# Expert first layer computed by token rows and turned back by transposes inside the main loop, with conditional weight loads and a different register-load call

A Trainium2 kernel in raw Bass, reviewed for correctness before it was run.

## The reference

~~~python
import numpy as np
import jax
import jax.numpy as jnp
def _softmax(x, axis=-1):
    return jax.nn.softmax(x, axis=axis)
def _gelu(x):
    return jax.nn.gelu(x, approximate=True)
def _silu(x):
    return jax.nn.silu(x)
def _sigmoid(x):
    return jax.nn.sigmoid(x)
def _layernorm(x, axis=-1, eps=1e-05):
    m = jnp.mean(x, axis=axis, keepdims=True)
    v = jnp.var(x, axis=axis, keepdims=True)
    return (x - m) / jnp.sqrt(v + eps)
def _scatter_add(tgt, idx, src, axis=0):
    return tgt.at[idx].add(src)
def _segment_sum(src, seg, n):
    return jax.ops.segment_sum(src, seg, n)
kernel_name = 'mk_gnn_ffn_d1_gnn_r8_db353d'
def setup_inputs(seed: int=0):
    np.random.seed(seed)
    _w = jnp.asarray
    def _rec_inputs():
        import jax
        import jax.numpy as jnp
        _gk = jax.random.key(seed)
        x = -0.0002117 + 1 * jax.random.normal(jax.random.fold_in(_gk, 1), (12500, 256), jnp.float32)
        _s = jax.random.randint(jax.random.fold_in(_gk, 2), (100000,), 0, 12500, jnp.int32)
        _d = jax.random.randint(jax.random.fold_in(_gk, 3), (100000,), 0, 12500, jnp.int32)
        _loop = jnp.arange(12500, dtype=jnp.int32)
        src = jnp.concatenate([_s, _d, _loop])
        dst = jnp.concatenate([_d, _s, _loop])
        _o = jnp.argsort(dst, stable=True)
        src = src[_o]
        dst = dst[_o]
        edge_weight = jax.random.uniform(jax.random.fold_in(_gk, 12), (212500,), jnp.float32, 0.0, 1)
        return (x, src, dst, edge_weight)
    x, src, dst, edge_weight = _rec_inputs()
    def _L0_gnn_setup():
        import jax, jax.numpy as jnp
        import numpy as np
        N_NODES = 12500
        key = jax.random.key(seed)
        k1, k2, k3, k4, k5, k6 = jax.random.split(key, 6)
        n, e, d_in, d_out = (N_NODES, 200000, 256, 256)
        features = jax.random.normal(k1, (n, d_in), dtype=jnp.float32)
        edge_src = jax.random.randint(k2, (e,), 0, n, dtype=jnp.int32)
        edge_dst = jax.random.randint(k3, (e,), 0, n, dtype=jnp.int32)
        edge_weight = jax.random.uniform(k4, (e,), dtype=jnp.float32)
        a = 1.0 / np.sqrt(d_out)
        W = jax.random.uniform(k5, (d_out, d_in), dtype=jnp.float32, minval=-a, maxval=a)
        b = jax.random.uniform(k6, (d_out,), dtype=jnp.float32, minval=-a, maxval=a)
        return {'features': features, 'edge_src': edge_src, 'edge_dst': edge_dst, 'edge_weight': edge_weight, 'W': W, 'b': b}
    _L0_gnn_all = _L0_gnn_setup()
    _L0_gnn_in = {k: v for k, v in _L0_gnn_all.items() if k in ('W', 'b')}
    del _L0_gnn_all
    def _L0_ffn_setup():
        import math
        import jax, jax.numpy as jnp
        import numpy as np
        CAPACITY_FACTOR = 1.25
        key = jax.random.key(seed)
        ks = jax.random.split(key, 5)
        B, L, D, F, E = (8, 1024, 256, 1024, 8)
        h = jax.random.normal(ks[0], (B, L, D), dtype=jnp.float32)
        gate_w = jax.random.normal(ks[1], (D, E), dtype=jnp.float32) * 0.02
        gate_b = jnp.zeros((E,), dtype=jnp.float32)
        w1 = jax.random.normal(ks[2], (E, D, F), dtype=jnp.float32) * (1.0 / math.sqrt(D))
        b1 = jnp.zeros((E, F), dtype=jnp.float32)
        w2 = jax.random.normal(ks[3], (E, F, D), dtype=jnp.float32) * (1.0 / math.sqrt(F))
        b2 = jnp.zeros((E, D), dtype=jnp.float32)
        return {'h': h, 'gate_w': gate_w, 'gate_b': gate_b, 'w1': w1, 'b1': b1, 'w2': w2, 'b2': b2}
    _L0_ffn_all = _L0_ffn_setup()
    _L0_ffn_in = {k: v for k, v in _L0_ffn_all.items() if k in ('gate_w', 'gate_b', 'w1', 'b1', 'w2', 'b2')}
    del _L0_ffn_all
    return {'x': x, 'src': src, 'dst': dst, 'edge_weight': edge_weight, 'L0_gnn_W': _L0_gnn_in['W'], 'L0_gnn_b': _L0_gnn_in['b'], 'L0_ffn_gate_w': _L0_ffn_in['gate_w'], 'L0_ffn_gate_b': _L0_ffn_in['gate_b'], 'L0_ffn_w1': _L0_ffn_in['w1'], 'L0_ffn_b1': _L0_ffn_in['b1'], 'L0_ffn_w2': _L0_ffn_in['w2'], 'L0_ffn_b2': _L0_ffn_in['b2']}
def reference(x, src, dst, edge_weight, L0_gnn_W, L0_gnn_b, L0_ffn_gate_w, L0_ffn_gate_b, L0_ffn_w1, L0_ffn_b1, L0_ffn_w2, L0_ffn_b2):
    import jax
    import jax.numpy as jnp
    def _L0_gnn_ref(features, edge_src, edge_dst, edge_weight, W, b):
        import jax, jax.numpy as jnp
        import numpy as np
        N_NODES = 12500
        msgs = features[edge_src] * edge_weight[:, None]
        agg = jax.ops.segment_sum(msgs, edge_dst, num_segments=N_NODES)
        return agg @ W.T + b
    def _L0_ffn_ref(h, gate_w, gate_b, w1, b1, w2, b2):
        import math
        import jax, jax.numpy as jnp
        import numpy as np
        CAPACITY_FACTOR = 1.25
        B, L, D = h.shape
        E = gate_w.shape[1]
        T = B * L
        C = max(1, math.ceil(CAPACITY_FACTOR * T / E))
        x = h.reshape(T, D)
        logits = x @ gate_w + gate_b
        probs = jax.nn.softmax(logits, axis=-1)
        idx = jnp.argmax(probs, axis=-1)
        prb = jnp.take_along_axis(probs, idx[:, None], axis=1)[:, 0]
        one_hot = jax.nn.one_hot(idx, E, dtype=jnp.float32)
        pos = (jnp.cumsum(one_hot, axis=0) * one_hot).sum(-1).astype(jnp.int32) - 1
        kept = pos < C
        pos_safe = jnp.where(kept, pos, C)
        buf = jnp.zeros((E, C, D), dtype=h.dtype).at[idx, pos_safe].set(x, mode='drop')
        hmid = jax.nn.relu(jnp.einsum('ecd,edf->ecf', buf, w1) + b1[:, None, :])
        ybuf = jnp.einsum('ecf,efd->ecd', hmid, w2) + b2[:, None, :]
        pos_g = jnp.minimum(pos, C - 1)
        y_tok = ybuf[idx, pos_g] * (prb * kept)[:, None]
        y = y_tok.reshape(B, L, D)
        y = jnp.nan_to_num(y, nan=0.0, posinf=10000.0, neginf=-10000.0)
        return y
    x = x + _L0_gnn_ref(_layernorm(x, axis=-1), src, dst, edge_weight, L0_gnn_W, L0_gnn_b)
    x = x + _L0_ffn_ref(_layernorm(x, axis=-1)[None], L0_ffn_gate_w, L0_ffn_gate_b, L0_ffn_w1, L0_ffn_b1, L0_ffn_w2, L0_ffn_b2)[0]
    return x
_drawn_inputs = setup_inputs
def setup_inputs(seed=0):
    import zlib
    import numpy as np
    out = dict(_drawn_inputs(seed))
    spreads = {'L0_ffn_gate_b': (0.0, 0.1), 'L0_ffn_b1': (0.0, 0.8), 'L0_ffn_b2': (0.0, 0.724)}
    factors = {}
    for name, (base, spread) in spreads.items():
        noise = np.random.default_rng([zlib.crc32(name.encode()), seed]).standard_normal(out[name].shape)
        drawn = base * np.exp(spread * noise) if base else spread * noise
        out[name] = jnp.asarray(drawn.astype(out[name].dtype))
    for name, factor in factors.items():
        out[name] = (out[name] * factor).astype(out[name].dtype)
    return out
~~~

## The kernel before

This version passed the check below.

Parts that the change does not touch are left out, as marked.

~~~python
from contextlib import ExitStack
import concourse.bass as bass
from concourse import mybir
P = 128
ALU = mybir.AluOpType
ACT = mybir.ActivationFunctionType
F32 = mybir.dt.float32
I32 = mybir.dt.int32
AX_X = mybir.AxisListType.X
QWIN = 32
TWIN = 96
CAPACITY_FACTOR = 1.25
EPS = 1e-5
FLT_MAX = 3.4028234663852886e38
RAW_GROUPS = 12
LN_TILES = 4
LN_BUFS = 5
LAG_TILES = 14
HOLD = 7
AHEAD = 3
ROW = 260
X_NMR, X_RSTD, X_GAIN, X_ID = 256, 257, 258, 259
NOBODY = 1 << 20
RING = 4
PADS = 384
GWIN = 197
BIG = 1e5
POOL_LAG = 4
ROWS_LAG = 5
XBUFS = 4
FLAG_AT = 6
DVE_ZERO = 11000
C_IDENT, C_TRI, C_IOTA = 0, 128, 256
C_RANK, C_QROW, C_TIE, C_PMOD, C_PID, C_ALL = 456, 464, 472, 480, 481, 482
# ... lines 35 to 54 left out
def schedule_of(tiles, experts, tokens):
# ... lines 56 to 74 left out
    def once(kind, v):
        if (kind, v) not in done:
            done.add((kind, v))
            events.append((kind, v))
    def plan(v, t):
        events.append(("plan", v))
        queue.append((v, t))
    moments = scaled = 0
    for t in range(-2, thirds):
# ... lines 84 to 104 left out
        for v, at in queue:
            if at + ROWS_LAG <= t:
                once("hl", v)
        if stage[4] is not None:
            events.append(("rb", stage[4]))
        if stage[2] is not None:
            events.append(("tn", stage[2]))
        if stage[3] is not None:
            events.append(("ra", stage[3]))
        if stage[1] is not None:
            events.append(("x2", stage[1]))
        part = pending.pop(0) if pending else None
        if part:
            events.append(part)
        if stage[3] is not None:
            events.append(("rk", stage[3]))
        if stage[2] is not None:
            events.append(("lg", stage[2]))
        if not pending and queue and queue[0][1] + HOLD <= t + 1:
            v, _ = queue.pop(0)
            pending += [("l1", v), ("l2", v)]
        coming = pending[0][1] if pending and pending[0][0] == "l1" else None
        if coming is not None:
            once("hl", coming)
            once("hn", coming)
        events.append(("turn", t))
        events.append(("add", t))
        if part and part[0] == "l2":
            events.append(("z", part[1]))
        if stage[0] is not None:
            events.append(("gnn", stage[0]))
        for v in plan_at.get(t, ()):
            plan(v, t)
        if coming is not None:
            once("tf", coming)
    a, b, c = tiles - 2, tiles - 1, tiles - 3
    def rest():
        if not pending and queue:
            v, _ = queue.pop(0)
            pending.extend([("l1", v), ("l2", v)])
        if pending:
            kind, v = pending.pop(0)
            if kind == "l1":
                for do in ("hl", "hn", "tf"):
                    once(do, v)
# ... lines 150 to 160 left out
    for t in (thirds, thirds + 1):
        for v in plan_at.get(t, ()):
            plan(v, t)
    rest()
    events += [("lg", a), ("x2", b), ("ra", a), ("rk", a)]
# ... lines 166 to 170 left out
    def plan_last():
        nonlocal planned
        if planned < visits:
            plan(planned, None)
            done.add(("hl", planned))
            planned += 1
    for _ in range(AHEAD):
        plan_last()
    while pending or queue:
        rest()
        if events[-1][0] == "l1":
            plan_last()
    order, seen, first, second, rows = [], set(), [], [], []
    for event in events:
        order.append(event)
        seen.add(event)
        if event[0] == "plan":
            first.append(event[1])
            second.append(event[1])
            if event[1] >= full:
                rows.append(event[1])
        for kind, waiting, last in (("wa", first, "l1"), ("wb", second, "z")):
            for v in list(waiting):
                if v < 2 or (last, v - 2) in seen:
                    order.append((kind, v))
                    seen.add((kind, v))
                    waiting.remove(v)
        for v in list(rows):
            if ("wb", max(v - 2, full - 1)) in seen:
                order.append(("hl", v))
                rows.remove(v)
    assert not first and not second and not rows
    return dict(events=order, full=full, visits=visits, batches=batches, after=after)
def gnn_moe_kernel(nc, x, src_t, dst_t, w_t, w_gnn, b_gnn, gate_w, gate_b, wfirst, wsecond, consts, pads, out,
                   sizes, F):
    N, D = x.shape
    E8 = gate_w.shape[2]
    FC = F // P
    KD = D // P
    HALF = FC // 2
    NT, G, SUBS, NC, QUEUE, QUARTERS = (sizes[q] for q in ("tiles", "group", "subs", "columns", "queue", "quarters"))
    T = 3 * NT
    COLS = NT * G
    OFF = [0, SUBS[0], SUBS[0] + SUBS[1]]
    QOFF = [[OFF[q] + sum(QUARTERS[q][:h]) for h in range(4)] for q in range(3)]
    LAST_ROWS = N - (NT - 1) * P
    CAP = capacity_of(N, E8)
    WINDOWS = NC // GWIN
    RAW = 3 * RAW_GROUPS
    PLAN = schedule_of(NT, E8, N)
    EVENTS, V, FULL, BATCHES, AFTER = (PLAN[q] for q in ("events", "visits", "full", "batches", "after"))
    OWN = {v: min(v, NT - 1) for v in range(V)}
    SEEN0 = E8 * QUEUE + P
    ROWS = SEEN0 + PADS
    W1 = KD * F + FC
    W2 = FC * D + D
    assert max(V - NT, 0) * D + (V - FULL) * ROW <= RING * SUBS[0] * D
    assert D == 2 * P and E8 == 8 and LAST_ROWS > 0 and NC * KD >= NT * D and V - NT <= G
    ln_dram = nc.dram_tensor("normed", (N, D), F32).ap()
    hbuf = nc.dram_tensor("rows_by_expert", (ROWS, ROW), F32).ap()
    with ExitStack() as ctx:
        def sb(name, shape, dt=F32):
            return ctx.enter_context(nc.sbuf_tensor(name, shape, dt))
        def sem(name):
            return ctx.enter_context(nc.semaphore(name))
        aggT = sb("aggT", [P, NC, KD])
# ... lines 237 to 240 left out
        onehot = sb("onehot", [P, RING * SUBS[0], QWIN])
        wsl = sb("wsl", [P, 2, W1 + W2])
        cst = sb("cst", [P, C_ALL])
        ones = sb("ones", [P, P])
# ... lines 245 to 251 left out
        ints = sb("ints", [33, max(4 * V, T)], I32)
        plan_i, base_i = ints[0:1, 0:4 * V], ints[32:33, 0:T]
        offs = sb("offs", [P, NT, 3])
        shift = sb("shift", [P, 2, TWIN])
# ... lines 256 to 270 left out
        hf = sb("hf", [P, D])
        hTf = sb("hTf", [P, KD, P])
        hmid = sb("hmid", [P, FC, P])
        tbuf = sb("tbuf", [P, D])
        ids = sb("ids", [P, V], I32)
# ... lines 276 to 278 left out
        ps = ctx.enter_context(nc.psum_tensor("ps", [P, 8, 512], F32))
        X2, TR, IN, H, Y = 2, 3, 4, 5, 7
        ident = cst[:, C_IDENT:C_IDENT + P]
        tri = cst[:, C_TRI:C_TRI + P]
        iota = cst[:, C_IOTA:C_IOTA + 200]
        rank8 = cst[:, C_RANK:C_RANK + E8]
        qrow = cst[:, C_QROW:C_QROW + E8]
        pmod = cst[:, C_PMOD:C_PMOD + 1]
        pid = cst[:, C_PID:C_PID + 1]
        node_cols = aggT[:, :, :].rearrange("p c k -> p (c k)")
        def w1_at(b):
            return wsl[:, b, 0:KD * F].rearrange("p (k f) -> p k f", k=KD)
        def b1_at(b):
            return wsl[:, b, KD * F:W1]
        def w2_at(b):
            return wsl[:, b, W1:W1 + FC * D].rearrange("p (c d) -> p c d", c=FC)
        def b2_at(b):
            return wsl[:, b, W1 + FC * D:W1 + W2]
        def hps(c):
            return ps[:, H + c // HALF, (c % HALF) * P:(c % HALF + 1) * P]
        def result(v):
            if v < NT:
                return node_cols[:, v * D:(v + 1) * D]
            return msg[:, v - NT, :]
        ring = msg[:, :, :].rearrange("p j d -> p (j d)")
        def rows_at(v):
            if v < FULL:
                return hin[:, v % 2, :]
            start = max(V - NT, 0) * D + (v - FULL) * ROW
            return ring[:, start:start + ROW]
        def rows_sem(v):
            return s_hin[v % 2] if v < FULL else s_last[v - FULL]
        def rows_used(v):
            return 16 * (v // 2 + 1) if v < FULL else 16
        space = wsl[:, :, :].rearrange("p a b -> p (a b)")
        def ln_buf(u):
            return space[:, u * LN_TILES * D:(u + 1) * LN_TILES * D].rearrange("p (t d) -> p t d", d=D)
# ... lines 316 to 327 left out
        g_col = space[:, at + 2 * G:at + 3 * G].bitcast(I32)
        assert at + 3 * G <= 2 * (W1 + W2) and G * GWIN <= LN_BUFS * LN_TILES * D
        g_hot = space[:, 0:G * GWIN].rearrange("p (j c) -> p j c", c=GWIN)
        s_const, s_dst, s_wgt, s_memset, s_zero, s_pre, s_prepe, s_flag = (
            sem(q) for q in ("s_const", "s_dst", "s_wgt", "s_memset", "s_zero", "s_pre", "s_prepe", "s_flag"))
        s_src = [sem(f"s_src{u}") for u in range(2)]
        s_gate = sem("s_gate")
        s_dlink, s_general = sem("s_dlink"), sem("s_general")
        s_lnx = [sem(f"s_lnx{u}") for u in range(LN_BUFS)]
        s_lnst = [sem(f"s_lnst{u}") for u in range(LN_BUFS)]
        s_lnmv, s_lnsd, s_lnsc, s_lny = sem("s_lnmv"), sem("s_lnsd"), sem("s_lnsc"), sem("s_lny")
        s_msg = [sem(f"s_msg{u}") for u in range(RING)]
        s_rawmv, s_rawsd, s_rawsc, s_norm = sem("s_rawmv"), sem("s_rawsd"), sem("s_rawsc"), sem("s_norm")
        s_onehot, s_shift = sem("s_onehot"), sem("s_shift")
        s_mm = [sem(f"s_mm{u}") for u in range(RING)]
        s_pair, s_turned, s_added = sem("s_pair"), sem("s_turned"), sem("s_added")
        s_xt = [sem(f"s_xt{u}") for u in range(XBUFS)]
        s_n1, s_x2, s_mv, s_sd, s_stat, s_h, s_tr, s_hTs, s_log, s_ls, s_exp, s_choice, s_rank, s_route = (
            sem(q) for q in ("s_n1", "s_x2", "s_mv", "s_sd", "s_stat", "s_h", "s_tr", "s_hTs", "s_log", "s_ls", "s_exp", "s_choice",
                             "s_rank", "s_route"))
        s_scat = [sem(f"s_scat{u}") for u in range(2)]
        s_padrow, s_pads = sem("s_padrow"), sem("s_pads")
        s_plan = sem("s_plan")
        s_hin = [sem(f"s_hin{b}") for b in range(2)]
        s_last = [sem(f"s_last{b}") for b in range(V - FULL)]
        s_w1 = [sem(f"s_w1_{b}") for b in range(2)]
        s_w2 = [sem(f"s_w2_{b}") for b in range(2)]
        s_hf, s_ft, s_hTf, s_l1, s_relu, s_l2, s_z, s_out = (
            sem(q) for q in ("s_hf", "s_ft", "s_hTf", "s_l1", "s_relu", "s_l2", "s_z", "s_out"))
        s_redo, s_redope = sem("s_redo"), sem("s_redope")
        g_col_s, g_msg, g_onehot, g_mm, g_dve = (sem(q) for q in ("g_col", "g_msg", "g_onehot", "g_mm", "g_dve"))
        r_in, r_act, r_pe, r_dve, r_out, r_go = (
            sem(q) for q in ("r_in", "r_act", "r_pe", "r_dve", "r_out", "r_go"))
        s_held = {q: sem("s_held_" + q) for q in ("sp", "act", "pe", "dve", "pool")}
        def hold(eng, name, semaphore, value):
            eng.wait_ge(semaphore, value)
            if not isinstance(value, int):
                eng.sem_inc(s_held[name], 1)
        class Links:
            def __init__(self, eng, semaphore):
                self.eng, self.semaphore, self.n = eng, semaphore, 0
            def mark(self, instruction):
                instruction.then_inc(self.semaphore, 1)
                self.n += 1
            def wait(self):
# ... lines 373 to 376 left out
        def rows_of(n):
            return LAST_ROWS if n == NT - 1 else P
        def third(t):
            g, q = divmod(t, 3)
            return g, q, t % RING, (t % RING) * SUBS[0]
        def arrived(t):
            return 16 * sum(SUBS[k % 3] for k in range(t % RING, t + 1, RING))
        def summed(t):
            return 4 * (t // RING + 1)
        def ln_tiles(b):
            return LN_TILES if b < BATCHES - 1 else -(-(N - b * P * LN_TILES) // P)
        def ln_rows(b, t):
            return P if b < BATCHES - 1 else min(P, N - b * P * LN_TILES - t * P)
        def ln_parts(b):
            return 1 if b < BATCHES - 1 else ln_tiles(b)
# ... lines 392 to 402 left out
        def all_normed(eng):
            for u in range(LN_BUFS):
                eng.wait_ge(s_lnst[u], ln_count(BATCHES - 1, u))
        def scattered(eng, n):
            eng.wait_ge(s_scat[n % 2], 16 * (n // 2 + 1))
        def scattered_to(eng, n):
            scattered(eng, n - 1)
            scattered(eng, n)
        def weights_used(v):
            return 16 * (v // 2 + 1)
        LINKS_REDO = 10
        block = ctx.enter_context(nc.Block())
        @block.sync
        def _(sp):
# ... lines 417 to 431 left out
                    scattered(sp, n - XBUFS)
                sp.dma_start(xrow[0:r, n % XBUFS, 0:D], x[n * P:n * P + r, :]).then_inc(s_xt[n % XBUFS], 16)
            for b in range(LN_BUFS):
                load_batch(b)
            for dst, source in ((wg_sb[:, :, :], w_gnn), (gw_sb[:, :, :], gate_w),
                                (bg_sb[:, :], b_gnn.partition_broadcast(P)),
                                (gb_sb[:, :], gate_b.partition_broadcast(P)), (hbuf[0:P, :], pads[0:P, :])):
                sp.dma_start(dst, source).then_inc(s_gate, 16)
            for b in range(LN_BUFS, BATCHES):
                load_batch(b)
            sp.wait_ge(s_memset, 1)
            load_x(0)
            load_x(1)
            sp.wait_ge(s_flag, 1)
            all_normed(sp)
            def rows(v):
                sp.wait_ge(s_plan, v + 1)
                row = sp.snap(sp.value_load(plan_i[0:1, 4 * v + 1:4 * v + 2], min_val=0, max_val=ROWS - P))
                if v < FULL:
                    scattered_to(sp, AFTER[v])
                else:
                    scattered_to(sp, NT - 1)
                    sp.wait_ge(s_pads, 16 * E8)
                    sp.wait_ge(s_gate, 80)
                if v >= FULL:
                    sp.wait_ge(s_n1, NT)
                elif v >= 2:
                    sp.wait_ge(s_z, v - 1)
                sp.dma_start(rows_at(v), hbuf[bass.ds(row, P), :]).then_inc(rows_sem(v), 16)
            def weights(v, signal, to, source):
                expert = sp.snap(sp.value_load(plan_i[0:1, 4 * v:4 * v + 1], min_val=0, max_val=E8 - 1))
                keep = sp.value_load(plan_i[0:1, 4 * v + 2:4 * v + 3], min_val=0, max_val=1)
                with sp.If(keep < 1):
                    sp.dma_start(to, source[bass.ds(expert, 1)].rearrange("e p c -> p (e c)")).then_inc(signal, 16)
                with sp.Else():
                    sp.sem_inc(signal, 16)
            def weights1(v):
                sp.wait_ge(s_plan, v + 1)
                if v >= 2:
                    sp.wait_ge(s_relu, 2 * (v - 1))
                weights(v, s_w1[v % 2], wsl[:, v % 2, 0:W1], wfirst)
            def weights2(v):
                sp.wait_ge(s_plan, v + 1)
                if v >= 2:
                    sp.wait_ge(s_z, v - 1)
                weights(v, s_w2[v % 2], wsl[:, v % 2, W1:W1 + W2], wsecond)
            def pad_queues():
                sp.wait_ge(s_padrow, 1)
                for e in range(E8):
                    row = sp.snap(sp.value_load(pad_i[0:1, e:e + 1], min_val=0, max_val=ROWS - PADS))
                    scattered_to(sp, NT - 3)
                    sp.dma_start(hbuf[bass.ds(row, PADS), :], pads).then_inc(s_pads, 16)
            for kind, *key in EVENTS:
                if kind == "rb" and key[0] + 2 < NT:
                    load_x(key[0] + 2)
                elif kind == "hl":
                    rows(key[0])
                elif kind == "wa":
                    weights1(key[0])
                elif kind == "wb":
                    weights2(key[0])
# ... lines 493 to 495 left out
            sp.wait_ge(s_redo, 2)
            redo = sp.value_load(flag_i[0:1, 1:2], min_val=0, max_val=1)
            with sp.If(redo >= 1):
                with sp.Fori(0, V) as v:
                    expert = sp.value_load(plan_i[0:1, bass.ds(v * 4, 1)], min_val=0, max_val=E8 - 1)
                    expert = sp.snap(expert)
                    hold(sp, "sp", r_go, v + 1)
                    for to, source in ((wsl[:, 0, 0:W1], wfirst), (wsl[:, 0, W1:W1 + W2], wsecond)):
                        sp.dma_start(to, source[bass.ds(expert, 1)].rearrange("e p c -> p (e c)")).then_inc(r_in, 16)
                    row = sp.snap(sp.value_load(plan_i[0:1, bass.ds(v * 4 + 1, 1)], min_val=0, max_val=ROWS - P))
                    sp.dma_start(hin[:, 0, :], hbuf[bass.ds(row, P), :]).then_inc(r_in, 16)
                sp.wait_ge(r_go, V + 1)
            with sp.Else():
                sp.sem_inc(s_held["sp"], 1)
        @block.gpsimd
        def _(pool):
            def gather(t):
# ... lines 513 to 519 left out
                for j in range(SUBS[q]):
                    col = g * G + OFF[q] + j
                    pool.indirect_dma_start(
                        out=msg[:, m + j, :], out_offset=None, in_=x if t < RAW else ln_dram,
                        in_offset=bass.IndirectOffsetOnAxis(ap=src_sb[:, col:col + 1], axis=0)).then_inc(s_msg[u], 16)
            def general():
                all_normed(pool)
                pool.wait_ge(s_flag, 1)
                fast = pool.value_load(flag_i[0:1, 0:1], min_val=0, max_val=1)
                with pool.If(fast < 1):
                    with pool.Fori(0, NT) as g:
                        hold(pool, "pool", g_col_s, g + 1)
                        for j in range(G):
                            pool.indirect_dma_start(
                                out=msg[:, j, :], out_offset=None, in_=ln_dram,
                                in_offset=bass.IndirectOffsetOnAxis(ap=g_col[:, j:j + 1], axis=0)).then_inc(g_msg, 16)
                    pool.wait_ge(s_general, 1)
                with pool.Else():
# ... lines 538 to 589 left out
        def _(act):
# ... lines 591 to 627 left out
            def pair_out(t):
                g, q, u, m = third(t)
                act.wait_ge(s_mm[u], summed(t))
                if t >= 2:
                    act.wait_ge(s_turned, t - 1)
                nc.scalar.copy(pairs[:, t % 2, :], ps[:, t % 2, 0:D]).then_inc(s_pair, 1)
            def node_norm(n):
                act.wait_ge(s_stat, n + 1)
# ... lines 636 to 640 left out
            def node_out(n):
                act.wait_ge(s_tr, n + 1)
                if n:
                    act.wait_ge(s_log, n)
                nc.scalar.copy(hTs[:, :, :], ps[:, TR, 0:D].rearrange("p (k t) -> p k t", k=KD)).then_inc(s_hTs, 1)
            def exponent(n):
                act.wait_ge(s_ls, n + 1)
                nc.scalar.activation(rt[:, 2 * E8:3 * E8], rt[:, E8:2 * E8], ACT.Exp, accum_out=sc[:, 1:2]
                                     ).then_inc(s_exp, 1)
            def expert_norm(v):
                act.wait_ge(rows_sem(v), rows_used(v))
                if v:
                    act.wait_ge(s_ft, v)
                row = rows_at(v)
                nc.scalar.activation(hf[:, :], row[:, 0:D], ACT.Identity, bias=row[:, X_NMR:X_NMR + 1],
                                     scale=row[:, X_RSTD:X_RSTD + 1]).then_inc(s_hf, 1)
            def expert_in(v):
                act.wait_ge(s_ft, v + 1)
                if v:
                    act.wait_ge(s_l1, 2 * v)
                nc.scalar.copy(hTf[:, :, :], ps[:, IN, 0:D].rearrange("p (k t) -> p k t", k=KD)).then_inc(s_hTf, 1)
            def relu(v):
                act.wait_ge(s_w1[v % 2], weights_used(v))
                for c in range(FC):
                    if c % HALF == 0:
                        act.wait_ge(s_l1, 2 * v + c // HALF + 1)
                    last = nc.scalar.activation(hmid[:, c, :], hps(c), ACT.Relu, bias=b1_at(v % 2)[:, c:c + 1])
                    if c % HALF == HALF - 1:
                        last.then_inc(s_relu, 1)
            for kind, *key in EVENTS:
                if kind == "raw":
                    message_roots(key[0])
                elif kind == "rn":
                    normalize_messages(key[0])
                elif kind == "ln":
                    batch_roots(key[0])
                elif kind == "lm":
                    normalize_batch(key[0])
                elif kind == "mm":
                    pair_out(key[0])
                elif kind == "x2":
                    node_root(key[0])
                    node_norm(key[0])
                elif kind == "tn":
                    node_out(key[0])
                elif kind == "ra":
                    exponent(key[0])
                elif kind == "hn":
                    expert_norm(key[0])
                elif kind == "tf":
                    expert_in(key[0])
                elif kind == "l1":
                    relu(key[0])
            act.wait_ge(s_redo, 2)
            redo = act.value_load(flag_i[0:1, 1:2], min_val=0, max_val=1)
            with act.If(redo >= 1):
                with act.Fori(0, V) as v:
                    hold(act, "act", r_in, v * 48 + 48)
                    nc.scalar.activation(hf[:, :], hin[:, 0, 0:D], ACT.Identity, bias=hin[:, 0, X_NMR:X_NMR + 1],
                                         scale=hin[:, 0, X_RSTD:X_RSTD + 1]).then_inc(r_act, 1)
                    hold(act, "act", r_pe, v * 3 + 1)
                    nc.scalar.copy(hTf[:, :, :], ps[:, IN, 0:D].rearrange("p (k t) -> p k t", k=KD)).then_inc(r_act, 1)
                    hold(act, "act", r_pe, v * 3 + 2)
                    for c in range(FC):
                        last = nc.scalar.activation(hmid[:, c, :], hps(c), ACT.Relu, bias=b1_at(0)[:, c:c + 1])
                    last.then_inc(r_act, 1)
            with act.Else():
                act.sem_inc(s_held["act"], 1)
        @block.tensor
        def _(pe):
            pe.wait_ge(s_memset, 1)
            pe.wait_ge(s_pre, 1)
            for q in range(3):
                for h in range(4):
                    start = QOFF[q][h]
                    last = nc.tensor.matmul(ps[:, H + q, h * NT:(h + 1) * NT], ones[0:1, :],
                                            rel[0:1, start:start + (NT - 1) * G + 1:G], start=True, stop=True)
                last.then_inc(s_prepe, 1)
            def check_flag():
                pe.wait_ge(s_const, 16)
                pe.wait_ge(s_pre, 2)
                nc.tensor.transpose(ps[0:1, TR, 0:P], chk[:, 0:1], ident).then_inc(s_prepe, 1)
                pe.wait_ge(s_pre, 3)
                nc.tensor.matmul(ps[:, TR, P:P + 1], ones[0:1, :], chk[0:1, 2:3], start=True, stop=True
                                 ).then_inc(s_prepe, 1)
            def aggregate(t):
# ... lines 727 to 768 left out
            def gnn(n):
# ... lines 770 to 773 left out
                for k in range(KD):
                    last = nc.tensor.matmul(ps[:, X2, 0:D], aggT[:, n * P:(n + 1) * P, k], wg_sb[:, k, :],
                                            start=k == 0, stop=k == KD - 1)
                last.then_inc(s_n1, 1)
            def turn_node(n):
# ... lines 779 to 782 left out
                for k in range(KD):
                    last = nc.tensor.transpose(ps[:, TR, k * P:(k + 1) * P], hrow[:, k * P:(k + 1) * P], ident)
                last.then_inc(s_tr, 1)
            def logits(n):
                pe.wait_ge(s_hTs, n + 1)
                for k in range(KD):
                    last = nc.tensor.matmul(ps[:, TR, D:D + E8], hTs[:, k, :], gw_sb[:, k, :],
                                            start=k == 0, stop=k == KD - 1)
                last.then_inc(s_log, 1)
            def ranks(n):
                r = rows_of(n)
                pe.wait_ge(s_choice, n + 1)
                choice = rt[0:r, 3 * E8:4 * E8]
                nc.tensor.matmul(ps[:, TR, D + E8:D + 2 * E8], tri[0:r, :], choice, start=True, stop=True)
                nc.tensor.matmul(ps[:, TR, D + 2 * E8:D + 3 * E8], ones[0:r, :], choice, start=True, stop=True
                                 ).then_inc(s_rank, 1)
            def turn_rows(v):
                pe.wait_ge(s_hf, v + 1)
                if v:
                    pe.wait_ge(s_hTf, v)
                for k in range(KD):
                    last = nc.tensor.transpose(ps[:, IN, k * P:(k + 1) * P], hf[:, k * P:(k + 1) * P], ident)
                last.then_inc(s_ft, 1)
            def layer1(v):
                pe.wait_ge(s_hTf, v + 1)
                pe.wait_ge(s_w1[v % 2], weights_used(v))
                for c in range(FC):
                    for k in range(KD):
                        last = nc.tensor.matmul(hps(c), w1_at(v % 2)[:, k, c * P:(c + 1) * P], hTf[:, k, :],
                                                start=k == 0, stop=k == KD - 1)
                    if c % HALF == HALF - 1:
                        last.then_inc(s_l1, 1)
            def layer2(v):
                pe.wait_ge(s_w2[v % 2], weights_used(v))
                if v:
                    pe.wait_ge(s_z, v)
                for c in range(FC):
                    if c % HALF == 0:
                        pe.wait_ge(s_relu, 2 * v + c // HALF + 1)
                    last = nc.tensor.matmul(ps[:, Y, 0:D], hmid[:, c, :], w2_at(v % 2)[:, c, :],
                                            start=c == 0, stop=c == FC - 1)
                last.then_inc(s_l2, 1)
            for kind, *key in EVENTS:
                if kind == "mm":
                    if key[0] == FLAG_AT:
                        check_flag()
                    aggregate(key[0])
                elif kind == "turn":
                    turn(key[0])
                elif kind == "general":
                    general()
                elif kind == "gnn":
                    gnn(key[0])
                elif kind == "tn":
                    turn_node(key[0])
                elif kind == "lg":
                    logits(key[0])
                elif kind == "rk":
                    ranks(key[0])
                elif kind == "tf":
                    turn_rows(key[0])
                elif kind == "l1":
                    layer1(key[0])
                elif kind == "l2":
                    layer2(key[0])
            pe.wait_ge(s_redo, 1)
            nc.tensor.transpose(ps[0:1, TR, 0:P], tbuf[:, 0:1], ident).then_inc(s_redope, 1)
            pe.wait_ge(s_redo, 2)
            redo = pe.value_load(flag_i[0:1, 1:2], min_val=0, max_val=1)
            with pe.If(redo >= 1):
                with pe.Fori(0, V) as v:
                    hold(pe, "pe", r_act, v * 3 + 1)
                    for k in range(KD):
                        last = nc.tensor.transpose(ps[:, IN, k * P:(k + 1) * P], hf[:, k * P:(k + 1) * P], ident)
                    last.then_inc(r_pe, 1)
                    hold(pe, "pe", r_act, v * 3 + 2)
                    for c in range(FC):
                        for k in range(KD):
                            last = nc.tensor.matmul(hps(c), w1_at(0)[:, k, c * P:(c + 1) * P], hTf[:, k, :],
                                                    start=k == 0, stop=k == KD - 1)
                    last.then_inc(r_pe, 1)
                    hold(pe, "pe", r_act, v * 3 + 3)
                    for c in range(FC):
                        last = nc.tensor.matmul(ps[:, Y, 0:D], hmid[:, c, :], w2_at(0)[:, c, :],
                                                start=c == 0, stop=c == FC - 1)
                    last.then_inc(r_pe, 1)
            with pe.Else():
                pe.sem_inc(s_held["pe"], 1)
        @block.vector
        def _(dve):
# ... lines 873 to 969 left out
            def prep(t):
                if t >= T:
                    return
                g, q, u, m = third(t)
                n, col = SUBS[q], g * G + OFF[q]
                if t >= RING:
                    dve.wait_ge(s_mm[u], summed(t - RING))
                if t == 0:
                    dve.wait_ge(s_wgt, 16)
                for j in range(n):
                    last = dve.tensor_scalar(onehot[:, m + j, :], iota[:, 0:QWIN], rel[:, col + j:col + j + 1],
                                             wgt[:, col + j:col + j + 1], ALU.is_equal, ALU.mult)
                last.then_inc(s_onehot, 1)
            def shift_matrix(t):
                if t >= T:
                    return
                g, q, u, m = third(t)
                if t >= 2:
                    dve.wait_ge(s_turned, t - 1)
                dve.tensor_scalar(shift[:, t % 2, :], iota[:, 0:TWIN], offs[:, g, q:q + 1], None, ALU.is_equal
                                  ).then_inc(s_shift, 1)
            def add(t):
                first = dve.snap(dve.value_load(base_i[:, t:t + 1], min_val=0, max_val=N - 1))
                dve.wait_ge(s_turned, t + 1)
                if t == 0:
                    dve.wait_ge(s_zero, 1)
                    link.wait()
                else:
                    dve.wait_ge(s_added, t)
                columns = aggT[:, bass.ds(first, TWIN), :].rearrange("p c k -> p k c")
                dve.tensor_tensor(columns, columns, ps[:, t % 2, D:D + KD * TWIN].rearrange("p (k c) -> p k c", k=KD),
                                  ALU.add).then_inc(s_added, 1)
            def general():
                fast = dve.value_load(flag_i[0:1, 0:1], min_val=0, max_val=1)
                with dve.If(fast < 1):
                    all_normed(dve)
                    dve.wait_ge(s_added, RAW)
                    dve.memset(aggT[:, :, :], 0.0).then_inc(g_dve, 1)
                    dve.wait_ge(g_dve, 1)
                    with dve.Fori(0, NT) as g:
                        start = g * (4 + 4 * WINDOWS) + 1
                        dve.tensor_copy(g_col, src_sb[:, bass.ds(g * G, G)]).then_inc(g_dve, 1)
                        dve.tensor_copy(g_at, dst_i[:, bass.ds(g * G, G)]).then_inc(g_dve, 1)
                        dve.tensor_copy(g_w, wgt[:, bass.ds(g * G, G)]).then_inc(g_dve, 1)
                        hold(dve, "dve", g_dve, start + 3)
                        dve.sem_inc(g_col_s, 1)
                        with dve.Fori(0, WINDOWS) as w:
                            step = start + 3 + w * 4
                            dve.tensor_tensor(g_hot, iota[:, 0:GWIN].unsqueeze(1).to_broadcast([P, G, GWIN]),
# ... lines 1019 to 1037 left out
                link(dve.tensor_scalar(rest, rest, flag_bc[:, 0:1], None, ALU.mult))
            def node(n):
                r = rows_of(n)
                row = xrow[:, n % XBUFS, :]
# ... lines 1042 to 1083 left out
            def pad_rows():
                link(dve.tensor_tensor(pad_i[0:1, :], seen[0:1, :], qrow[0:1, :], ALU.add))
                dve.sem_inc(s_padrow, 1)
            def plan(v):
                avail, score, tmp = (pl[0:1, j * E8:(j + 1) * E8] for j in range(3))
                most, enough = pl[0:1, 3 * E8:3 * E8 + 1], pl[0:1, 3 * E8 + 1:3 * E8 + 2]
# ... lines 1090 to 1109 left out
            def combine(v):
                row = rows_at(v)
                dve.wait_ge(rows_sem(v), rows_used(v))
                link.mark(dve.tensor_copy(ids[:, v:v + 1], row[:, X_ID:X_ID + 1]))
                dve.wait_ge(s_w2[v % 2], weights_used(v))
                dve.wait_ge(s_l2, v + 1)
                link(dve.tensor_tensor(tbuf[:, :], ps[:, Y, 0:D], b2_at(v % 2), ALU.add))
                dve.wait_ge(s_n1, min(v + 1, NT))
# ... lines 1118 to 1190 left out
def kernel(**inputs):
# ... lines 1192 to 1195 left out
    N, D = x.shape
    edges = inputs["src"].shape[0]
    experts = inputs["L0_ffn_gate_w"].shape[1]
    F = inputs["L0_ffn_b1"].shape[1]
    z = layout_of(N, edges, experts)
    COLS = z["tiles"] * z["group"]
# ... lines 1202 to 1234 left out
    args = {name: nc.dram_tensor(f"in_{name}", a.shape, mybir.dt.from_np(a.dtype), kind="ExternalInput").ap()
            for name, a in arrays.items()}
    out = nc.dram_tensor("out_x", (N, D), F32, kind="ExternalOutput").ap()
# ... lines 1238 to 1241 left out
~~~

## The change

For visits that run inside the main loop, the first expert layer now keeps the 128 tokens stationary and streams 512 weight columns per matmul. This replaces sixteen narrow matmuls with four wide ones. ACT copies the row-major result into `hmid`, PE transposes it back chunk by chunk, and ReLU with bias then runs as before at a new event `th`. The weight DMAs use `cond=keep < 1` instead of an If/Else, each visit's expert and keep values are loaded once for both weight halves, and the register loads skip the runtime bounds check.

~~~diff
--- before.py
+++ after.py
@@ -128,8 +128,10 @@
             once("hl", coming)
             once("hn", coming)
         events.append(("turn", t))
         events.append(("add", t))
+        if part and part[0] == "l1":
+            events.append(("th", part[1]))
         if part and part[0] == "l2":
             events.append(("z", part[1]))
         if stage[0] is not None:
             events.append(("gnn", stage[0]))
@@ -199,9 +201,10 @@
             if ("wb", max(v - 2, full - 1)) in seen:
                 order.append(("hl", v))
                 rows.remove(v)
     assert not first and not second and not rows
-    return dict(events=order, full=full, visits=visits, batches=batches, after=after)
+    turned = sum(kind == "th" for kind, *_ in order)
+    return dict(events=order, full=full, visits=visits, batches=batches, after=after, turned=turned)
 def gnn_moe_kernel(nc, x, src_t, dst_t, w_t, w_gnn, b_gnn, gate_w, gate_b, wfirst, wsecond, consts, pads, out,
                    sizes, F):
     N, D = x.shape
     E8 = gate_w.shape[2]
@@ -217,9 +220,10 @@
     CAP = capacity_of(N, E8)
     WINDOWS = NC // GWIN
     RAW = 3 * RAW_GROUPS
     PLAN = schedule_of(NT, E8, N)
-    EVENTS, V, FULL, BATCHES, AFTER = (PLAN[q] for q in ("events", "visits", "full", "batches", "after"))
+    EVENTS, V, FULL, BATCHES, AFTER, TURNED = (PLAN[q] for q in (
+        "events", "visits", "full", "batches", "after", "turned"))
     OWN = {v: min(v, NT - 1) for v in range(V)}
     SEEN0 = E8 * QUEUE + P
     ROWS = SEEN0 + PADS
     W1 = KD * F + FC
@@ -295,8 +299,9 @@
         def b2_at(b):
             return wsl[:, b, W1 + FC * D:W1 + W2]
         def hps(c):
             return ps[:, H + c // HALF, (c % HALF) * P:(c % HALF + 1) * P]
+        hid_rows = hmid[:, :, :].rearrange("p (a c) t -> p a (c t)", a=2)
         def result(v):
             if v < NT:
                 return node_cols[:, v * D:(v + 1) * D]
             return msg[:, v - NT, :]
@@ -353,8 +358,9 @@
         s_w1 = [sem(f"s_w1_{b}") for b in range(2)]
         s_w2 = [sem(f"s_w2_{b}") for b in range(2)]
         s_hf, s_ft, s_hTf, s_l1, s_relu, s_l2, s_z, s_out = (
             sem(q) for q in ("s_hf", "s_ft", "s_hTf", "s_l1", "s_relu", "s_l2", "s_z", "s_out"))
+        s_hid, s_hidt = sem("s_hid"), sem("s_hidt")
         s_redo, s_redope = sem("s_redo"), sem("s_redope")
         g_col_s, g_msg, g_onehot, g_mm, g_dve = (sem(q) for q in ("g_col", "g_msg", "g_onehot", "g_mm", "g_dve"))
         r_in, r_act, r_pe, r_dve, r_out, r_go = (
             sem(q) for q in ("r_in", "r_act", "r_pe", "r_dve", "r_out", "r_go"))
@@ -443,11 +449,15 @@
             load_x(0)
             load_x(1)
             sp.wait_ge(s_flag, 1)
             all_normed(sp)
+            def planned(v, which, most):
+                return sp.snap(nc.values_load(
+                    plan_i[0:1, 4 * v + which:4 * v + which + 1], engines=[mybir.EngineType.SP], min_val=0,
+                    max_val=most, skip_runtime_bounds_check_because="the plan picks one of the queues"))
             def rows(v):
                 sp.wait_ge(s_plan, v + 1)
-                row = sp.snap(sp.value_load(plan_i[0:1, 4 * v + 1:4 * v + 2], min_val=0, max_val=ROWS - P))
+                row = planned(v, 1, ROWS - P)
                 if v < FULL:
                     scattered_to(sp, AFTER[v])
                 else:
                     scattered_to(sp, NT - 1)
@@ -457,25 +467,22 @@
                     sp.wait_ge(s_n1, NT)
                 elif v >= 2:
                     sp.wait_ge(s_z, v - 1)
                 sp.dma_start(rows_at(v), hbuf[bass.ds(row, P), :]).then_inc(rows_sem(v), 16)
-            def weights(v, signal, to, source):
-                expert = sp.snap(sp.value_load(plan_i[0:1, 4 * v:4 * v + 1], min_val=0, max_val=E8 - 1))
-                keep = sp.value_load(plan_i[0:1, 4 * v + 2:4 * v + 3], min_val=0, max_val=1)
-                with sp.If(keep < 1):
-                    sp.dma_start(to, source[bass.ds(expert, 1)].rearrange("e p c -> p (e c)")).then_inc(signal, 16)
-                with sp.Else():
-                    sp.sem_inc(signal, 16)
+            chosen = {}
             def weights1(v):
                 sp.wait_ge(s_plan, v + 1)
+                expert, keep = chosen[v] = planned(v, 0, E8 - 1), planned(v, 2, 1)
                 if v >= 2:
                     sp.wait_ge(s_relu, 2 * (v - 1))
-                weights(v, s_w1[v % 2], wsl[:, v % 2, 0:W1], wfirst)
+                sp.dma_start(wsl[:, v % 2, 0:W1], wfirst[bass.ds(expert, 1)].rearrange("e p c -> p (e c)"),
+                             cond=keep < 1).then_inc(s_w1[v % 2], 16)
             def weights2(v):
-                sp.wait_ge(s_plan, v + 1)
+                expert, keep = chosen.pop(v)
                 if v >= 2:
                     sp.wait_ge(s_z, v - 1)
-                weights(v, s_w2[v % 2], wsl[:, v % 2, W1:W1 + W2], wsecond)
+                sp.dma_start(wsl[:, v % 2, W1:W1 + W2], wsecond[bass.ds(expert, 1)].rearrange("e p c -> p (e c)"),
+                             cond=keep < 1).then_inc(s_w2[v % 2], 16)
             def pad_queues():
                 sp.wait_ge(s_padrow, 1)
                 for e in range(E8):
                     row = sp.snap(sp.value_load(pad_i[0:1, e:e + 1], min_val=0, max_val=ROWS - PADS))
@@ -658,13 +665,19 @@
                 act.wait_ge(s_ft, v + 1)
                 if v:
                     act.wait_ge(s_l1, 2 * v)
                 nc.scalar.copy(hTf[:, :, :], ps[:, IN, 0:D].rearrange("p (k t) -> p k t", k=KD)).then_inc(s_hTf, 1)
+            def layer_rows(v):
+                if v:
+                    act.wait_ge(s_l2, v)
+                for half in range(2):
+                    act.wait_ge(s_l1, 2 * v + half + 1)
+                    nc.scalar.copy(hid_rows[:, half, :], ps[:, H + half, :]).then_inc(s_hid, 1)
             def relu(v):
                 act.wait_ge(s_w1[v % 2], weights_used(v))
                 for c in range(FC):
                     if c % HALF == 0:
-                        act.wait_ge(s_l1, 2 * v + c // HALF + 1)
+                        act.wait_ge(s_hidt if v < TURNED else s_l1, 2 * v + c // HALF + 1)
                     last = nc.scalar.activation(hmid[:, c, :], hps(c), ACT.Relu, bias=b1_at(v % 2)[:, c:c + 1])
                     if c % HALF == HALF - 1:
                         last.then_inc(s_relu, 1)
             for kind, *key in EVENTS:
@@ -688,9 +701,11 @@
                 elif kind == "hn":
                     expert_norm(key[0])
                 elif kind == "tf":
                     expert_in(key[0])
-                elif kind == "l1":
+                elif kind == "l1" and key[0] < TURNED:
+                    layer_rows(key[0])
+                elif kind in ("l1", "th"):
                     relu(key[0])
             act.wait_ge(s_redo, 2)
             redo = act.value_load(flag_i[0:1, 1:2], min_val=0, max_val=1)
             with act.If(redo >= 1):
@@ -802,8 +817,24 @@
                     pe.wait_ge(s_hTf, v)
                 for k in range(KD):
                     last = nc.tensor.transpose(ps[:, IN, k * P:(k + 1) * P], hf[:, k * P:(k + 1) * P], ident)
                 last.then_inc(s_ft, 1)
+            def layer1_rows(v):
+                pe.wait_ge(s_hTf, v + 1)
+                pe.wait_ge(s_w1[v % 2], weights_used(v))
+                for half in range(2):
+                    for k in range(KD):
+                        last = nc.tensor.matmul(ps[:, H + half, :], hTf[:, k, :],
+                                                w1_at(v % 2)[:, k, half * HALF * P:(half + 1) * HALF * P],
+                                                start=k == 0, stop=k == KD - 1)
+                    last.then_inc(s_l1, 1)
+            def turn_layer(v):
+                for c in range(FC):
+                    if c % HALF == 0:
+                        pe.wait_ge(s_hid, 2 * v + c // HALF + 1)
+                    last = nc.tensor.transpose(hps(c), hmid[:, c, :], ident)
+                    if c % HALF == HALF - 1:
+                        last.then_inc(s_hidt, 1)
             def layer1(v):
                 pe.wait_ge(s_hTf, v + 1)
                 pe.wait_ge(s_w1[v % 2], weights_used(v))
                 for c in range(FC):
@@ -840,8 +871,12 @@
                 elif kind == "rk":
                     ranks(key[0])
                 elif kind == "tf":
                     turn_rows(key[0])
+                elif kind == "l1" and key[0] < TURNED:
+                    layer1_rows(key[0])
+                elif kind == "th":
+                    turn_layer(key[0])
                 elif kind == "l1":
                     layer1(key[0])
                 elif kind == "l2":
                     layer2(key[0])
@@ -988,9 +1023,11 @@
                     dve.wait_ge(s_turned, t - 1)
                 dve.tensor_scalar(shift[:, t % 2, :], iota[:, 0:TWIN], offs[:, g, q:q + 1], None, ALU.is_equal
                                   ).then_inc(s_shift, 1)
             def add(t):
-                first = dve.snap(dve.value_load(base_i[:, t:t + 1], min_val=0, max_val=N - 1))
+                first = dve.snap(nc.values_load(
+                    base_i[:, t:t + 1], engines=[mybir.EngineType.DVE], min_val=0, max_val=N - 1,
+                    skip_runtime_bounds_check_because="the first target of a third is a node"))
                 dve.wait_ge(s_turned, t + 1)
                 if t == 0:
                     dve.wait_ge(s_zero, 1)
                     link.wait()
~~~

## The check

The check is the build for the chip, then a run in the instruction-level simulator with its race detector on. The run must end, and the outputs must be finite and agree with the reference within bounds. The ways it can end:

A. it passes
B. a data race: two accesses to the same memory (SBUF, PSUM or DRAM) that nothing orders, a PSUM bank conflict among them
C. a semaphore race: a wait that different increments can meet, or an increment or clear that is not ordered with a wait and can change what the wait sees
D. deadlock or hang: instructions wait on each other for ever, whether the build finds the cycle, the simulator stops, or the run times out
E. NaN or inf turns up in an output or on the way
F. wrong values: finite, but they differ from the reference by more than the check allows
G. a read of memory that was never written or still holds another tile's data, or an access out of bounds
H. the build refuses the kernel: no space, an operand or instruction that the hardware rules do not allow, or a check of the builder such as low-precision accumulation
I. the chip stops the program with an error

## The review, before the run

**PSUM banks 5 and 6 (`H`, `H + 1`).** These banks now go through four steps per visit.
- `layer1_rows(v)` overwrites what `relu(v-1)` read. PE has already run `layer2(v-1)`, which waits for `s_relu` up to 2(v-1)+2, so both halves have been read.
- The ACT copy of a half waits for `s_l1 >= 2 * v + half + 1`.
- `turn_layer` rewrites bank 5 after `s_hid >= 2v+1` and bank 6 after `2v+2`. While ACT copies bank 6, PE transposes only into bank 5.
- ReLU reads bank 5 after `s_hidt >= 2v+1`, while PE may be writing bank 6.

No step puts two engines in one bank unordered. A 512-column fp32 output is exactly one 2 KiB bank, which the Trainium skill's PSUM page gives as the limit for a matmul.

**`hmid`.** `layer_rows(v)` waits for `s_l2 >= v`, so `layer2(v-1)` has finished reading it. The earlier transposes precede that on PE. ReLU overwrites a half only after the last transpose of that half raises `s_hidt`; the other half is disjoint.

**Counts.** `s_l1`, `s_hid`, `s_hidt` and `s_relu` each rise by 2 per turned visit. The absolute values 2v+1 and 2v+2 need the turned visits to be exactly 0..TURNED-1. `th` is emitted only when the loop pops an `l1`. Visits leave the queue in order, and `rest()` emits the `l1` of later ones only, so the prefix is contiguous. The first unturned visit waits on `s_l1`, which both variants raise twice. `expert_in` still waits for `s_l1 >= 2 * v`, after every read of `hTf`.

**Deadlock.** ReLU moves from `l1` to `th`, behind `rk`, `lg`, `turn` and `add`.
- PE must pass `ranks`, `logits` and `turn(t)` before `turn_layer`. Their ACT inputs (`node_out`, `pair_out`) belong to earlier events, so ACT waiting at `th` withholds nothing they need.
- SP places `wa` for v right after `l1` of v-2, and `weights1` now waits until `th` of v-2. No SP event lies between `l1` and `th` that PE, ACT or DVE needs to get there.
- `layer2(v)` comes in the following part, after `th`.

**Weights.** `s_relu >= 2 * (v - 1)` still implies that the w1 matmuls and the bias reads of v-2 are done. `weights2` drops its `s_plan` wait, but `wa` precedes `wb` for every v, because `l1` of v-2 precedes `z` of v-2. SP has therefore already waited in `weights1`. `chosen.pop(v)` always finds its entry, and few entries are live at once. Slot reuse is guarded by the same waits whether or not a DMA is skipped.

**Layout.** `hTf[:, k, :]` is [d, token] and the w1 slice is [d, 512], so the product is [token, f]. `hid_rows` merges 4×128 contiguous columns, so `hmid[:, c, :]` is the token-major block of chunk c. Its transpose is [f, token], which is what `hps(c)` held before. Bias still lies on partitions, and the K sum still has two terms in fp32. A pad token affects only its own row or column, as before.

**Register loads.** Ranges and addresses are unchanged. The old bounded loads passed on these ranges, so skipping the check exposes no new index. The `plan_i` loads still follow the `s_plan` wait.

**Capacity.** Two more semaphores bring the total to roughly 110 of 256. No new SBUF or PSUM is allocated.

**Least trusted place.** `cond=keep < 1).then_inc(s_w1[v % 2], 16)` replaces an explicit `sp.sem_inc(signal, 16)` in the Else. A skipped transfer must still deliver its 16. If it did not, the first visit with keep = 1 would leave PE below `weights_used(v)` for ever. The code shown cannot settle this, nor the exact signature of `values_load`. The deliberate removal of the Else branch suggests that the increment is part of the conditional form.

Chances: A 0.81, B 0.03, C 0.02, D 0.05, E 0.01, F 0.02, G 0.01, H 0.04, I 0.01.

Forecast: A

## The result

The version passed the check. It also gave the right result on a Trainium2 chip.

## Which parts matter

Each of these was run through the same check:

- the change without its part at lines 806 to 992 (from `def layer1(v):`) of the kernel before: deadlocked ("DeadlockException: Deadlock detected! / simulate(): machine quiescent with 48 timeline(s) still parked — deadlock: /   core 0 I-12560: parked on SemWait { wait: SyncWait { sync_type: semaphore, id: 198, ant_name: Some("s_hidt"), wait_mode: sem_ge_imm, wait_value: Some(1), wait_reg: None }, receive_overhead_ns: 8 }")

## Why

The version passed the check and was right on a chip. One run with a part left out tests the link between PE and ACT. The other points below come from reading the code and agree with the pass.

**The new `s_hidt` link.** In a turned visit, ACT runs `layer_rows` at `l1` and `relu` at `th`. The wait in `relu` is `act.wait_ge(s_hidt if v < TURNED else s_l1, 2 * v + c // HALF + 1)`. Only `turn_layer` on PE raises `s_hidt`.

The run that left out the part from old line 806 removed `layer1_rows`, `turn_layer` and their dispatch, along with the DVE register-load edit. ACT's `relu(0)`, first half, needs 2·0 + 0 + 1 = 1. The message names `s_hidt` with wait value 1.

In code order, PE's old `layer1(0)` raises `s_l1` twice and ACT copies both halves. ACT then parks in `relu(0)`, and `layer2(0)`, later on PE, waits for `s_relu`. Nothing holds the semaphore back: its producer is absent. The ACT and PE halves of the change are one protocol.

**Counts.** With FC = 8 and HALF = 4, each turned visit gives 2 to each of `s_l1`, `s_hid`, `s_hidt` and `s_relu`. The absolute thresholds need the turned visits to be 0 to TURNED-1. `th` is appended only under `if part and part[0] == "l1"`, visits leave `queue` in order, and `rest()` comes later. If TURNED also covered a `rest()` visit, ACT would run `layer_rows` for it and never `relu`, and its `layer2` would wait for ever (not run).

**Banks 5 and 6.** PE may overwrite them with visit v because `layer2(v-1)`, earlier on PE, waits for `s_relu` up to 2(v-1)+2. ACT copies a bank after `act.wait_ge(s_l1, 2 * v + half + 1)`. PE transposes back after `pe.wait_ge(s_hid, 2 * v + c // HALF + 1)`, and ReLU follows `s_hidt`. When one engine works early on the other half, it is in the other bank. A single `s_hid` increment before the second copy, used for both halves, would leave PE's write unordered against ACT's read in bank 6 (not run). Both matmul sums are closed before the transposes begin, so no partial sum is open there.

**`hmid`.** It now holds row-major values first, then ReLU's output. `act.wait_ge(s_l2, v)` keeps the copy behind `layer2(v-1)`'s reads. The `s_l1` wait that follows also comes after those reads, since `layer2(v-1)` precedes `layer1_rows(v)` on PE, and the old `relu` wrote `hmid` behind `s_l1` with no `s_l2` wait and passed. Whether the extra wait is needed was not run.

**Values.** `layer1_rows` gives [token, f]. `hid_rows` merges four contiguous 128-column chunks, and each transpose restores [f, token] in `hps(c)`. Bias therefore still lies on partitions, and `layer2` reads the layout it read before.

**Weight slots.** `sp.wait_ge(s_relu, 2 * (v - 1))` covers both ReLU halves of visit v-2, so its first-layer matmuls and bias reads are over. `weights2` has no `s_plan` wait of its own, but `wa` for a visit always precedes `wb`, and `chosen.pop(v)` uses values loaded after the wait in `weights1`.

**Not settled.** `weights_used(v)` expects 16 per visit even when the transfer is skipped. The pass fits a conditional DMA that still delivers 16, but the planning lines are left out, so how many visits skipped is not shown. No run isolates `cond=` or the `values_load` calls.

## On a chip

The simulator alone would leave open whether a skipped conditional DMA still raises its semaphore by 16 on the chip, which no skill page states. The chip run gave the right result, which fits that behaviour as far as its inputs made a visit skip; for visits with keep = 1 nothing more is shown.

## The review in hindsight

The forecast was right. The deciding step was tracing `hmid` and banks 5 and 6 through copy, transpose and ReLU with the thresholds 2v+1 and 2v+2, together with the argument that the turned visits form a prefix. The run with the PE part left out confirms that the `s_hidt` link is load-bearing from its first value.

Two steps were weaker than they read. "The deliberate removal of the Else branch suggests that the increment is part of the conditional form" argues from the edit rather than from a rule of the builder; the review did mark this as its least trusted place.

"Two more semaphores bring the total to roughly 110 of 256" assumed that all 256 ids are free to the kernel. The tool message gives `s_hidt` id 198, so ids may not start at zero and the real margin was not established.

## What to carry to other kernels

When a producer and consumer pair is rerouted through a new semaphore, check that both engines take the new path for exactly the same visits: here, with PE's side left out (and a DVE load edit with it), ACT parked on its first wait for `s_hidt`. When a buffer or PSUM bank gains extra roles within one visit, list every write and read in order and name the wait behind each step, half by half. When an If/Else around a DMA becomes a conditional DMA, check that the skipped case still delivers the full increment that later absolute thresholds count on.
